# A change to a kernel

A Trainium2 kernel in Tile for eight cores. Each change is traced through the code before it is run; then its result is given, and at the end why.

## The inputs

From the reference program:

~~~python
kernel_name = 'mk_cond_resid_d1_seqx_r2_324d77'
_drawn_inputs = setup_float32
def setup_float32(seed: int=0):
    np.random.seed(seed)
    _w = jnp.asarray
    def _rec_inputs():
        import jax
        import jax.numpy as jnp
        _rk = jax.random.key(0)
        x = 7.22e-05 + 1 * jax.random.normal(jax.random.fold_in(_rk, 1), (16, 512, 1024), jnp.float32)
        _lenS = 512 - jax.random.randint(jax.random.fold_in(_rk, 7), (16,), 0, max(1, 512 // 4) + 1, jnp.int32)
        _lenS2 = 512 - jax.random.randint(jax.random.fold_in(_rk, 8), (16,), 0, max(1, 512 // 4) + 1, jnp.int32)
        cond_2048 = jax.random.bernoulli(jax.random.fold_in(_rk, 11), 0.5063, (16, 1024)).astype(jnp.float32)
        return (x, cond_2048)
    x, cond_2048 = _rec_inputs()
    def _L0_cond_setup():
        import jax, jax.numpy as jnp
        import numpy as np
        NH = 8
        NEG = -1e+30
        key = jax.random.key(0)
        k1, k2, k3, k4 = jax.random.split(key, 4)
        B, D, T = (4, 512, 1024)
        x = jax.random.normal(k1, (B, D, T), dtype=jnp.float32)
        mask = jax.random.randint(k2, (B, T), 0, 2).astype(jnp.float32)
        lim = float(np.sqrt(6.0 / (D + D)))
        Wq = jax.random.uniform(k3, (D, D), dtype=jnp.float32, minval=-lim, maxval=lim)
        Wo = jax.random.uniform(k4, (D, D), dtype=jnp.float32, minval=-lim, maxval=lim)
        return {'x': x, 'mask': mask, 'Wq': Wq, 'Wo': Wo}
    _L0_cond_all = _L0_cond_setup()
    _L0_cond_in = {k: v for k, v in _L0_cond_all.items() if k in ('Wq', 'Wo')}
    del _L0_cond_all
    return {'x': x, 'cond_2048': cond_2048, 'L0_cond_Wq': _L0_cond_in['Wq'], 'L0_cond_Wo': _L0_cond_in['Wo']}
def setup_float32(seed=0):
    import zlib
    import numpy as np
    out = dict(_drawn_inputs(seed))
    spreads = {}
    factors = {}
    for name, (base, spread) in spreads.items():
        noise = np.random.default_rng([zlib.crc32(name.encode()), seed]).standard_normal(out[name].shape)
        drawn = base * np.exp(spread * noise) if base else spread * noise
        out[name] = jnp.asarray(drawn.astype(out[name].dtype))
    for name, factor in factors.items():
        out[name] = (out[name] * factor).astype(out[name].dtype)
    return out
def setup_inputs():
    return {k: jnp.asarray(v).astype(jnp.bfloat16) for k, v in setup_float32(0).items()}
~~~

## The kernel

This version passes the check below.

~~~python
import numpy as np
from concourse import mybir
from concourse.libnrt import get_dma_mask_from_physical, logical_to_physical_core_id
BF = mybir.dt.bfloat16
F16 = mybir.dt.float16
F32 = mybir.dt.float32
I32 = mybir.dt.int32
U16 = mybir.dt.uint16
U32 = mybir.dt.uint32
AF = mybir.ActivationFunctionType
ALU = mybir.AluOpType
AX = mybir.AxisListType
ET = mybir.EngineType
NB = 2
H = 8
DK = 64
D = 512
T = 1024
NS = 576
NSG = 641
MCOL = NSG
UCOL = 0
SCALE = 0.125
QC = [[(0, 192), (192, 256), (448, 128)], [(0, 192), (192, 192), (384, 192)]]
TC = [[(0, 304), (304, 464), (768, 256)], [(0, 304), (304, 352), (656, 368)]]
TG = [[306, 468, 258], [306, 354, 372]]
NSW = 128
def input_shard_spec():
    return {
        "x": (("core_a", "core_b", "hbm"), None, None),
        "cond_2048": (("core_a", "core_b", "hbm"), None),
    }
def _consts():
    p = np.arange(128)
    cols = {}
    parts = []
    at = 0
    def put(name, a):
        nonlocal at
        a = np.asarray(a, dtype=np.float32)
        cols[name] = (at, at + a.shape[1])
        parts.append(a)
        at += a.shape[1]
    put("ident", np.eye(128))
    put("upper", (p[:, None] < p[None, :]))
    put("half", np.stack([np.broadcast_to(((p % 16) // 8 == h)[None, :], (128, 128)) for h in range(2)], 1).reshape(128, 256))
    put("sel", np.stack([(p[:, None] == 2 * np.arange(64)[None, :] + h) for h in range(2)], 1).reshape(128, 128))
    put("iota16", np.broadcast_to(np.arange(16)[None], (128, 16)))
    ic = np.concatenate([np.arange(36), np.arange(32, 36), [0]])
    put("iotac", np.broadcast_to(ic[None], (128, 41)))
    put("tval", p[:, None] * 8 + np.arange(8)[None])
    put("slot", np.stack([p, 128 + p, 256 + p, 384 + p, 512 + p % 64], 1))
    return np.concatenate(parts, 1).astype(np.float16), cols
def kernel(tc, ins, outs):
    nc = tc.nc
    out = outs[0]
    x_in, m_in, wq_in, wo_in = ins["x"], ins["cond_2048"], ins["L0_cond_Wq"], ins["L0_cond_Wo"]
    carr, cc_cols = _consts()
    ctab = nc.inline_tensor(carr)
    from contextlib import ExitStack
    es = ExitStack()
    with es:
        recvp = es.enter_context(tc.sbuf_pool(name="recv", bufs=1))
        cp = es.enter_context(tc.sbuf_pool(name="const", bufs=1))
        wp = es.enter_context(tc.sbuf_pool(name="work", bufs=1))
        xp = es.enter_context(tc.sbuf_pool(name="xi", bufs=5))
        bp = es.enter_context(tc.sbuf_pool(name="batch", bufs=2))
        pp = es.enter_context(tc.sbuf_pool(name="probs", bufs=4))
        ps_s = es.enter_context(tc.psum_pool(name="ps_s", bufs=2))
        ps_v = es.enter_context(tc.psum_pool(name="ps_v", bufs=2))
        ps_m = es.enter_context(tc.psum_pool(name="ps_m", bufs=2))
        NCH = NB * 6
        w0, w1, w2 = (2 * t for _, t in TC[0])
        early = [recvp.tile([128, 7 * (w0 + w1)], BF, name=f"early{pr}") for pr in range(2)]
        late = [recvp.tile([128, 7 * w2], BF, name=f"late{pr}") for pr in range(2)]
        next0 = [recvp.tile([128, 7 * 2 * TC[1][0][1]], BF, name=f"next{pr}") for pr in range(2)]
        def slots(tile, at, w):
            return tile[:, 7 * at:7 * (at + w)].rearrange("p (r w) -> p r w", r=7)
        recv = [slots(early[pr], 0, w0) for pr in range(2)] + [slots(early[pr], w0, w1) for pr in range(2)] + [slots(late[pr], 0, w2) for pr in range(2)]
        recv += [slots(next0[pr], 0, 2 * TC[1][0][1]) for pr in range(2)]
        n1, n2 = (2 * TC[1][c][1] for c in (1, 2))
        recv += [slots(early[pr], 0, n1) for pr in range(2)] + [slots(early[pr], n1, n2) for pr in range(2)]
        mk = cp.tile([128, NB, 8], BF, name="mk")
        ct = cp.tile([128, carr.shape[1]], F16, name="ct")
        xs = [wp.tile([128, 4, T], BF, name=f"x{b}") for b in range(NB)]
        wq = xp.tile([128, 4, D], BF, name="wq", tag="xi")
        wo = xp.tile([128, 4, D], BF, name="wo", tag="xi")
        with tc.manual_schedule(engines={ET.SP}):
            nc.sync.dma_start(out=mk[:], in_=m_in.rearrange("b (p j) -> p b j", j=8))
            nc.sync.dma_start(out=ct[:], in_=ctab[:, :])
            for pr in range(2):
                nc.sync.dma_start(out=xs[0][:, 2 * pr:2 * pr + 2], in_=x_in[0, 256 * pr:256 * (pr + 1), :].rearrange("(a p) t -> p a t", p=128))
                nc.sync.dma_start(out=wq[:, :, 256 * pr:256 * pr + 256], in_=wq_in.rearrange("(a p) i -> p a i", p=128)[:, :, 256 * pr:256 * pr + 256])
            for pr in range(2):
                nc.sync.dma_start(out=xs[1][:, 2 * pr:2 * pr + 2], in_=x_in[1, 256 * pr:256 * (pr + 1), :].rearrange("(a p) t -> p a t", p=128))
            nc.sync.dma_start(out=wo[:], in_=wo_in.rearrange("(a p) i -> p a i", p=128))
        def cst(name, lo=0, hi=None):
            a, b = cc_cols[name]
            return ct[:, a + lo:(b if hi is None else a + hi)]
        junk = cp.tile([128, 128], BF, name="junk")
        nc.vector.memset(junk[:].bitcast(U32), 0)
        one8 = cp.tile([128, 8], F32, name="one8")
        nc.vector.memset(one8[:], 1.0)
        onem = cp.tile([128, 128], F16, name="onem")
        nc.vector.memset(onem[:], 1.0)
        ident = cp.tile([128, 128], BF, name="ident")
        wqT = cp.tile([128, 4, D], BF, name="wqT")
        woT = cp.tile([128, 4, D], BF, name="woT")
        V = [wp.tile([128, 5, 4, 130], BF, name=f"V{b}") for b in range(NB)]
        qT = [wp.tile([128, 4, NS], BF, name=f"qT{b}") for b in range(NB)]
        oc = [wp.tile([128, 2, NS + 1, 2], BF, name=f"oc{b}") for b in range(NB)]
        def clear_pads(b):
            nc.gpsimd.memset(V[b][:, 4].rearrange("p a b -> p (a b)").bitcast(U32), 0)
        def warm(n):
            for _ in range(n):
                wt = ps_v.tile([128, 512], F32, name="wt", tag="pv")
                nc.tensor.matmul(wt[:], lhsT=junk[:, 0:128], rhs=junk[:].unsqueeze(1).to_broadcast([128, 4, 128]), start=True, stop=True)
        cs = cp.tile([128, NB, 8], F16, name="cs")
        rowtot = cp.tile([128, NB], F16, name="rowtot")
        offs = cp.tile([128, 2, NB], F32, name="offs")
        vi = cp.tile([128, NB, 8], I32, name="vi")
        ab = cp.tile([128, 2, NB, 8], I32, name="ab")
        abf = cp.tile([128, 2, NB, 8], F16, name="abf")
        tm = cp.tile([128, NB, 8], F16, name="tm")
        gidx = [cp.tile([128, 41], U16, name=f"gidx{b}") for b in range(NB)]
        uidx = [[cp.tile([128, -(-TG[b][c] // 16)], U16, name=f"uidx{b}_{c}") for c in range(3)] for b in range(NB)]
        valid = cp.tile([128, NB, 5], F32, name="valid")
        vm = cp.tile([128, NB, 8], F16, name="vm")
        def number_slots():
            for b in range(NB):
                nc.vector.tensor_tensor_scan(out=cs[:, b], data0=one8[:], data1=mk[:, b], initial=0.0, op0=ALU.mult, op1=ALU.add)
            nc.vector.tensor_copy(out=rowtot[:], in_=cs[:, :, 7])
            off = ps_m.tile([128, 2, NB], F32, name="off", tag="m")
            nc.tensor.matmul(off[:, 0], lhsT=cst("upper"), rhs=rowtot[:], start=True, stop=True)
            nc.tensor.matmul(off[:, 1], lhsT=onem[:], rhs=rowtot[:], start=True, stop=True)
            nc.vector.tensor_tensor(out=tm[:], in0=mk[:], in1=cst("tval").unsqueeze(1).to_broadcast([128, NB, 8]), op=ALU.mult)
            nc.vector.tensor_copy(out=ident[:], in_=cst("ident"))
            nc.vector.tensor_copy(out=offs[:], in_=off[:])
            nc.vector.scalar_tensor_tensor(out=vi[:], in0=cs[:], scalar=-1.0, in1=offs[:, 0].unsqueeze(2).to_broadcast([128, NB, 8]), op0=ALU.add, op1=ALU.add)
            nc.vector.tensor_scalar(out=ab[:, 0], in0=vi[:], scalar1=4, scalar2=None, op0=ALU.arith_shift_right)
            nc.vector.tensor_scalar(out=ab[:, 1], in0=vi[:], scalar1=15, scalar2=None, op0=ALU.bitwise_and)
            nc.vector.tensor_copy(out=abf[:], in_=ab[:])
        bmr = [cp.tile([128, 8, 8, 16], F16, name=f"bmr{b}") for b in range(NB)]
        am = [cp.tile([128, 8, 41], F16, name=f"am{b}") for b in range(NB)]
        um = [cp.tile([128, 2, 128], F16, name=f"um{b}") for b in range(NB)]
        def gather_digits(b):
            bm = cp.tile([128, 8, 16], F16, name=f"bm{b}")
            nc.vector.tensor_tensor(out=bm[:], in0=cst("iota16").unsqueeze(1).to_broadcast([128, 8, 16]), in1=abf[:, 1, b].unsqueeze(2).to_broadcast([128, 8, 16]), op=ALU.is_equal)
            nc.vector.tensor_tensor(out=am[b][:], in0=cst("iotac").unsqueeze(1).to_broadcast([128, 8, 41]), in1=abf[:, 0, b].unsqueeze(2).to_broadcast([128, 8, 41]), op=ALU.is_equal)
            nc.vector.tensor_tensor(out=bm[:], in0=bm[:], in1=tm[:, b].unsqueeze(2).to_broadcast([128, 8, 16]), op=ALU.mult)
            nc.vector.tensor_copy(out=bmr[b][:], in_=bm[:].unsqueeze(2).to_broadcast([128, 8, 8, 16]))
        def gather_index_sum(b, gp):
            for j in range(8):
                nc.tensor.matmul(gp, lhsT=bmr[b][:, j].rearrange("p a c -> p (a c)"), rhs=am[b][:, j], start=j == 0, stop=j == 7)
        def output_digits(b):
            nc.vector.scalar_tensor_tensor(out=vm[:, b], in0=vi[:, b], scalar=1.0, in1=mk[:, b], op0=ALU.add, op1=ALU.mult)
            for h in range(2):
                nc.vector.tensor_tensor(out=um[b][:, h].rearrange("p (a j) -> p a j", j=8), in0=vm[:, b].unsqueeze(1).to_broadcast([128, 16, 8]), in1=cst("half", 128 * h, 128 * h + 128).rearrange("p (a j) -> p a j", j=8), op=ALU.mult)
        def gather_index_store(b, gp):
            nc.vector.tensor_copy(out=gidx[b][:], in_=gp)
        def output_index_sum(b, up):
            for h in range(2):
                nc.tensor.matmul(up, lhsT=um[b][:, h], rhs=cst("sel", 64 * h, 64 * h + 64), start=h == 0, stop=h == 1)
        def output_index_store(b, up):
            for c in range(3):
                w = uidx[b][c].shape[1]
                lo = TC[b][c][0] // 16
                top = float(QC[b][c][0] + QC[b][c][1])
                m = min(w, 64 - lo)
                if m < w:
                    nc.vector.memset(uidx[b][c][:], 0)
                nc.vector.tensor_scalar_min(out=uidx[b][c][:, 0:m], in0=up[:, lo:lo + m], scalar1=top)
        def transpose_weight(src, dst, its, acts):
            for it in its:
                tp = ps_m.tile([128, D], BF, name="tp", tag="m")
                for ot in range(4):
                    nc.tensor.transpose(tp[:, 128 * ot:128 * (ot + 1)], src[:, ot, 128 * it:128 * (it + 1)], ident[:])
                if it in acts:
                    nc.scalar.copy(out=dst[:, it], in_=tp[:])
                else:
                    nc.vector.tensor_copy(out=dst[:, it], in_=tp[:])
        xc = [None] * NB
        xsum = [cp.tile([128, 4], F32, name=f"xsum{b}") for b in range(NB)]
        xi = {}
        def interleave(b, dt, act):
            pr, e = dt // 2, dt % 2
            if e == 0:
                xi[b, pr] = xp.tile([128, T, 2], BF, name="xi", tag="xi")
            if act:
                nc.scalar.activation(out=xi[b, pr][:, :, e], in_=xs[b][:, dt], func=AF.Copy, accum_out=xsum[b][:, dt:dt + 1])
            else:
                nc.vector.tensor_scalar(out=xi[b, pr][:, :, e], in0=xs[b][:, dt], scalar1=1.0, scalar2=None, op0=ALU.mult, op1=ALU.add, accum_out=xsum[b][:, dt:dt + 1])
        def gather_x_slot(b):
            xc[b] = bp.tile([128, 2, NSG + 1, 2], BF, name="xc")
        def gather_x(b, pr):
            nc.gpsimd.indirect_copy(
                out=xc[b][:, pr, 0:NSG, :].bitcast(U32).rearrange("p a b -> p (a b)"),
                data=xi[b, pr][:].bitcast(U32).rearrange("p a b -> p (a b)"),
                idxs=gidx[b][:, 0:41], i_know_this_is_slow=True)
        def mark_valid(b):
            nc.vector.tensor_scalar(out=valid[:, b], in0=cst("slot"), scalar1=offs[:, 1, b:b + 1], scalar2=None, op0=ALU.is_lt)
        def valid_columns(b):
            nc.gpsimd.tensor_copy(out=V[b][:, 0:4, :, 0:130:129], in_=valid[:, b, 0:4].unsqueeze(2).unsqueeze(3).to_broadcast([128, 4, 4, 2]))
            for e in range(2):
                r = slice(64 * e, 64 * e + 64)
                nc.gpsimd.tensor_copy(out=V[b][r, 4, :, 129 * e:129 * e + 1], in_=valid[r, b, 4:5].unsqueeze(1).to_broadcast([64, 4, 1]))
        def vproj(b, vp, st, dts):
            for dt in dts:
                nc.tensor.matmul(vp, lhsT=xc[b][:, dt // 2, 128 * st:128 * (st + 1), dt % 2], rhs=wqT[:, dt], start=dt == 0, stop=dt == 3)
        def vstore(b, vp, st, act):
            v3 = vp.rearrange("p (h d) -> p h d", h=4)
            vld = valid[:, b, st:st + 1]
            if st < 4:
                if act:
                    nc.scalar.activation(out=V[b][:, st, :, 1:129], in_=v3, func=AF.Copy, scale=vld)
                else:
                    nc.vector.tensor_scalar(out=V[b][:, st, :, 1:129], in0=v3, scalar1=vld, scalar2=None, op0=ALU.mult)
            else:
                for e in range(2):
                    r = slice(64 * e, 64 * e + 64)
                    nc.vector.tensor_scalar(out=V[b][r, st, :, 1 + 64 * e:65 + 64 * e], in0=v3[r, :, 64 * e:64 * e + 64], scalar1=vld[r], scalar2=None, op0=ALU.mult)
        def transpose_q(b, hp, act):
            tp = ps_m.tile([128, 640], BF, name="tq", tag="m")
            for st in range(5):
                nc.tensor.transpose(tp[:, 128 * st:128 * (st + 1)], V[b][:, st, hp, 1:129], ident[:])
            if act and hp % 2 == 0:
                nc.scalar.copy(out=qT[b][:, hp, 0:512], in_=tp[:, 0:512])
            else:
                nc.vector.tensor_copy(out=qT[b][:, hp, 0:512], in_=tp[:, 0:512])
            nc.vector.tensor_copy(out=qT[b][0:64, hp, 512:576], in_=tp[0:64, 512:576])
            nc.vector.tensor_copy(out=qT[b][64:128, hp, 512:576], in_=tp[64:128, 576:640])
        def mean_column(b):
            for pr in range(2):
                nc.vector.tensor_scalar_mul(out=xc[b][:, pr, MCOL, :], in0=xsum[b][:, 2 * pr:2 * pr + 2], scalar1=1.0 / T)
        def uniform_sum(b, qm):
            for mt in range(4):
                for dt in range(4):
                    nc.tensor.matmul(qm[:, mt:mt + 1], lhsT=wqT[:, dt, 128 * mt:128 * (mt + 1)], rhs=xc[b][:, dt // 2, MCOL, dt % 2:dt % 2 + 1], start=dt == 0, stop=dt == 3)
        def uniform_rows(s, qm):
            s.ctxT = bp.tile([128, 4, s.qn + 1], BF, name="ctxTu", tag="ctxT")
            nc.vector.tensor_copy(out=s.ctxT[:, :, UCOL], in_=qm)
        class Chunk:
            def __init__(s, b, c):
                s.b, s.c = b, c
                s.q0, s.qn = QC[b][c]
                s.nt = -(-s.qn // 128)
                s.at = [ti * (s.qn - 128) for ti in range(s.nt)]
                s.kpt = min(4, 512 // s.qn)
                s.u = 1 if c == 0 else 0
                s.P = {}
                s.g = {}
                s.y = {}
                s.ctxT = None
            def units(s):
                u = [(s, hp, k0) for hp in range(4) for k0 in range(0, 4, s.kpt)]
                u.insert(2 if s.c == 0 else 0, (s, -1, 0))
                return u
        def fill(u):
            s, hp, k0 = u
            b, q0, qn = s.b, s.q0, s.qn
            sp = ps_s.tile([128, 2, 512], F32, name="s", tag="s")
            if hp < 0:
                for h, e in ((0, 0), (2, 1), (1, 0), (3, 1), (2, 0), (0, 1), (3, 0), (1, 1)):
                    r = slice(64 * e, 64 * e + 64)
                    nc.tensor.matmul(sp[r, h // 2, (h % 2) * qn:(h % 2 + 1) * qn], lhsT=qT[b][r, h, 512:576], rhs=qT[b][r, h, q0:q0 + qn], start=True, stop=True)
                P = pp.tile([128, 4, qn], BF, name="P4", bufs=2)
                nc.scalar.activation(out=P[:].rearrange("p (a b) q -> p a (b q)", a=2), in_=sp[:, :, 0:2 * qn], func=AF.Exp, scale=SCALE)
                s.P4 = P
            else:
                for kt in range(s.kpt):
                    for e in range(2):
                        r = slice(64 * e, 64 * e + 64)
                        nc.tensor.matmul(sp[:, e, kt * qn:(kt + 1) * qn], lhsT=qT[b][r, hp, 128 * (k0 + kt):128 * (k0 + kt + 1)], rhs=qT[b][r, hp, q0:q0 + qn], start=True, stop=True)
                P = pp.tile([128, 2, s.kpt, qn], BF, name="P", tag="P")
                nc.scalar.activation(out=P[:].rearrange("p e k q -> p e (k q)"), in_=sp[:, :, 0:s.kpt * qn], func=AF.Exp, scale=SCALE)
                s.P[hp, k0] = P
        def pv(s, hp):
            b = s.b
            o2 = ps_v.tile([128, 2, 130], F32, name="pv", tag="pv")
            s.cn = getattr(s, "cn", {})
            cn = s.cn[hp] = bp.tile([128, 2, 2, DK], BF, name="cn")
            rc = bp.tile([128, 2, 2], F32, name="rc")
            nt, w = s.nt, 128
            for ti in range(nt):
                o = s.at[ti]
                for e in range(2):
                    for kt in range(5):
                        src = s.P[hp, kt // s.kpt * s.kpt][:, e, kt % s.kpt, o:o + w] if kt < 4 else s.P4[:, hp, o:o + w]
                        nc.tensor.matmul(o2[0:w, ti, 65 * e:65 * e + 65], lhsT=src, rhs=V[b][:, kt, hp, 65 * e:65 * e + 65], start=kt == 0, stop=kt == 4)
            nc.vector.reciprocal(rc[0:w, 0:nt], o2[0:w, 0:nt, 0:130:129])
            nc.vector.tensor_tensor(out=cn[0:w, 0:nt], in0=o2[0:w, 0:nt, 1:129].rearrange("p t (e d) -> p t e d", e=2), in1=rc[0:w, 0:nt].unsqueeze(3).to_broadcast([w, nt, 2, DK]), op=ALU.mult)
        def tail(s, hp):
            if s.ctxT is None:
                s.ctxT = bp.tile([128, 4, s.qn], BF, name="ctxT", tag=f"ctxT")
            tp = ps_m.tile([128, s.qn], BF, name="tc", tag="m")
            for ti in range(s.nt):
                nc.tensor.transpose(tp[:, s.at[ti]:s.at[ti] + 128], s.cn[hp][:, ti].rearrange("p e d -> p (e d)"), ident[:])
            nc.vector.tensor_copy(out=s.ctxT[:, hp, s.u:], in_=tp[:])
        def wo_proj(s, pr):
            b, c, q0, qn = s.b, s.c, s.q0, s.qn
            t0, tw = TC[b][c]
            op = ps_m.tile([128, 2, qn + s.u], F32, name="op", tag="m")
            for e in range(2):
                for hp in range(4):
                    nc.tensor.matmul(op[:, e], lhsT=woT[:, hp, 256 * pr + 128 * e:256 * pr + 128 * e + 128], rhs=s.ctxT[:, hp], start=hp == 0, stop=hp == 3)
            nc.vector.tensor_copy(out=oc[b][:, pr, 1 + q0 - s.u:1 + q0 + qn, :].rearrange("p q e -> p e q"), in_=op[:])
            g = bp.tile([128, TG[b][c], 2], BF, name=f"g{b}{c}", tag="g", bufs=2)
            nc.gpsimd.indirect_copy(
                out=g[:].bitcast(U32).rearrange("p a b -> p (a b)"),
                data=oc[b][:, pr, 0:1 + q0 + qn].bitcast(U32).rearrange("p a b -> p (a b)"),
                idxs=uidx[b][c][:], i_know_this_is_slow=True)
            s.g[pr] = g
        def finish(s, pr, parts):
            b, c = s.b, s.c
            t0, tw = TC[b][c]
            y = s.y.get(pr)
            if y is None:
                y = s.y[pr] = bp.tile([128, 2, tw], BF, name=f"y{b}{c}", tag="y", bufs=3)
            for a in parts:
                eng = nc.vector if pr == 0 else nc.gpsimd
                eng.tensor_tensor(out=y[:, a], in0=xs[b][:, 2 * pr + a, t0:t0 + tw], in1=s.g[pr][:, 0:tw, a], op=ALU.add)
            if parts[-1] == 1:
                ship((s.b * 3 + s.c) * 2 + pr, s.b, s.c, pr, y)
        def out_view(core, b, c, pr):
            t0, tw = TC[b][c]
            return out[core * NB + b].rearrange("(a p) t -> p a t", p=128)[:, 2 * pr:2 * pr + 2, t0:t0 + tw]
        link = [None, None]
        links = es.enter_context(ExitStack())
        def open_link(n, ks):
            links.close()
            link[0] = links.enter_context(tc.collective(replica_groups=[list(range(8))], shared_outs=[recv[k] for k in ks], sems=7 * len(ks), stream=f"s{n}"))
            link[1] = ks[0]
        def ship(k, b, c, pr, y):
            yf = y[:].rearrange("p a t -> p (a t)")
            cc, sems = link[0], link[0].sems[7 * (k - link[1]):7 * (k - link[1]) + 7]
            for arm in tc.SwitchCoreId([ET.Pool, ET.SP], n=NSW):
                me = arm.logical % 8
                root = logical_to_physical_core_id(arm.logical - me, arm.node_id_4)
                if me == 0:
                    cc.wait_entry_barrier(synchronizes=[])
                    nc.sync.dma_start(out=out_view(0, b, c, pr), in_=y[:])
                    for r in range(1, 8):
                        ph = logical_to_physical_core_id(arm.logical + r, arm.node_id_4)
                        cc.wait_inc(sems[r - 1], bin(get_dma_mask_from_physical(ph, root)).count("1"), acquire=[recv[k][:, r - 1]])
                        nc.sync.dma_start(out=out_view(r, b, c, pr), in_=recv[k][:, r - 1].rearrange("p (a t) -> p a t", a=2))
                else:
                    mask = get_dma_mask_from_physical(int(arm) % 128, root)
                    cc.remote_dma(recv[k][:, me - 1], yf, remote_sem=sems[me - 1], pid=root % 8, routing_id=arm.pa.rid, dma_engine_mask=mask)
        with tc.manual_schedule(engines={ET.PE, ET.DVE, ET.Activation, ET.Pool}):
            clear_pads(0)
            open_link(0, range(8))
            warm(6)
            number_slots()
            warm(8)
            gather_digits(0)
            gp = ps_m.tile([128, 41], F32, name="gp", tag="m")
            gather_index_sum(0, gp[:])
            gather_index_store(0, gp[:])
            interleave(0, 0, True)
            interleave(0, 1, True)
            gather_x_slot(0)
            gather_x(0, 0)
            transpose_weight(wq, wqT, (0, 1), (1,))
            interleave(0, 2, True)
            interleave(0, 3, False)
            gather_x(0, 1)
            for b in range(NB):
                mark_valid(b)
                if b == 1:
                    clear_pads(1)
                valid_columns(b)
            warm(5)
            chunks = [Chunk(b, c) for b in range(NB) for c in range(3)]
            units = [u for s in chunks for u in s.units()]
            va = [ps_s.tile([128, 2, 512], F32, name="s", tag="s") for _ in range(2)]
            vps = [va[st // 2][:, st % 2] for st in range(4)]
            gather_digits(1)
            for b in range(NB):
                output_digits(b)
            vproj(0, vps[0], 0, (0, 1))
            transpose_weight(wq, wqT, (2,), (2,))
            vproj(0, vps[1], 1, (0, 1))
            transpose_weight(wq, wqT, (3,), ())
            v4 = ps_m.tile([128, D], F32, name="vp", tag="m")
            vps.append(v4[:])
            for st in range(2, 5):
                vproj(0, vps[st], st, (0, 1))
            misc = ps_v.tile([128, 256], F32, name="misc", tag="pv")
            gp, ups, qmp = misc[:, 0:41], [misc[:, 64 + 64 * b:128 + 64 * b] for b in range(NB)], misc[:, 192:196]
            gather_index_sum(1, gp)
            interleave(1, 0, True)
            interleave(1, 1, False)
            gather_index_store(1, gp)
            mean_column(0)
            gather_x_slot(1)
            gather_x(1, 0)
            interleave(1, 2, True)
            interleave(1, 3, False)
            gather_x(1, 1)
            for st in range(5):
                vproj(0, vps[st], st, (2, 3))
            for b in range(NB):
                output_index_sum(b, ups[b])
            uniform_sum(0, qmp)
            for st in range(5):
                vstore(0, vps[st], st, st in (0, 2, 3))
            vq = ps_v.tile([128, 512], F32, name="vq", tag="pv")
            vproj(1, vq[:], 0, (0, 1))
            extra = {}
            def place(i, f):
                extra.setdefault(i, []).append(f)
            for hp in range(4):
                transpose_q(0, hp, True)
            uniform_rows(chunks[0], qmp)
            for b in range(NB):
                output_index_store(b, ups[b])
            fill(units[0])
            vproj(1, vq[:], 0, (2, 3))
            vstore(1, vq[:], 0, False)
            def vpiece(st):
                vp = ps_m.tile([128, D], F32, name="vp", tag="m")
                vproj(1, vp[:], st, range(4))
                vstore(1, vp[:], st, False)
            def uniform1():
                qp = ps_m.tile([128, 8], F32, name="qp", tag="m")
                uniform_sum(1, qp[:, 0:4])
                uniform_rows(chunks[3], qp[:, 0:4])
            place(1, lambda: transpose_weight(wo, woT, (0, 1), ()))
            place(3, lambda: transpose_weight(wo, woT, (2, 3), ()))
            for st in range(1, 5):
                place(5 + 2 * st, lambda st=st: vpiece(st))
            place(5, lambda: mean_column(1))
            for hp, at in enumerate((20, 22, 22, 23)):
                place(at, lambda hp=hp: transpose_q(1, hp, False))
            place(25, uniform1)
            later, after, soon = {}, {}, {}
            done = set()
            for i, (s, hp, k0) in enumerate(units):
                if 0 < i + 1 < len(units):
                    fill(units[i + 1])
                for f in soon.pop(i, []):
                    f()
                for f in extra.pop(i, []):
                    f()
                for f in after.pop(i, []):
                    f()
                for f in later.pop(i, []):
                    f()
                if hp >= 0 and k0 + s.kpt >= 4:
                    ok = max(i, units.index((s, -1, 0)))
                    after.setdefault(ok + 1, []).append(lambda s=s, h=hp: pv(s, h))
                    later.setdefault(ok + 3, []).append(lambda s=s, h=hp: tail(s, h))
                    if hp == 3:
                        later.setdefault(ok + 4, []).append(lambda s=s: wo_proj(s, 0))
                        later.setdefault(ok + 4, []).append(lambda s=s: wo_proj(s, 1))
                        soon.setdefault(ok + 5, []).append(lambda s=s: finish(s, 0, (0, 1)))
                        soon.setdefault(ok + 5, []).append(lambda s=s: finish(s, 1, (0, 1)))
                        if s.b == 1 and s.c < 2:
                            later.setdefault(ok + 7, []).append(lambda k=8 + 2 * s.c: open_link(k, (k, k + 1)))
            for i in sorted(after):
                for f in after[i]:
                    f()
            for i in sorted(set(later) | set(soon)):
                for f in soon.get(i, []) + later.get(i, []):
                    f()
~~~

## The check

Each version is built for the chip and then run in the instruction-level simulator with its race detector on. The run must end, and the outputs must be finite and agree with the reference within bounds. A version can fail by a data race, a semaphore race, a deadlock, NaN or inf, wrong values, a read of memory that it has not written, or a refusal by the build. The simulator fills memory that was never written with NaN and refuses most reads of bytes that still belong to an earlier tile. Tile gives a tile its slot at its first write; tiles of one tag take their slots in the order in which the code first writes them, while other ready work may be reordered; a deadlock over slots is found when the kernel is built. The race detector takes semaphore waits and drains, with what follows from them, as order. Queue order serves between TensorE's matmuls and transposes, except in the row-tile case below; on another engine it does not order a compute instruction's write after an earlier compute instruction's read, whatever the distance. It also counts as data races, when nothing orders them, two engines on one PSUM bank and 32-partition quadrant, reads included; two matmuls from different row tiles of one tiling mode into one bank and quadrant; and two Pool instructions in which different Q7 cores both read or both write the same 16 partitions, the cores being counted from each operand's start partition. A wait on an engine's compute instruction covers its earlier compute instructions. Most reads of SBUF or PSUM bytes last written under another tensor's name are refused, padding included.

## Change 1, to the kernel above

~~~diff
--- before.py
+++ after.py
@@ -21,6 +21,9 @@
 MCOL = NSG
 UCOL = 0
 SCALE = 0.125
+NEG = -1e30
+NRC = NB * 3 * 4
+TINY = 1e-30
 QC = [[(0, 192), (192, 256), (448, 128)], [(0, 192), (192, 192), (384, 192)]]
 TC = [[(0, 304), (304, 464), (768, 256)], [(0, 304), (304, 352), (656, 368)]]
 TG = [[306, 468, 258], [306, 354, 372]]
@@ -49,8 +52,109 @@
     ic = np.concatenate([np.arange(36), np.arange(32, 36), [0]])
     put("iotac", np.broadcast_to(ic[None], (128, 41)))
     put("tval", p[:, None] * 8 + np.arange(8)[None])
+    lim = np.zeros((128, NB, 8))
+    for b in range(NB):
+        for c, (t0, tw) in enumerate(TC[b]):
+            t = p[:, None] * 8 + np.arange(8)[None]
+            lim[:, b][(t >= t0) & (t < t0 + tw)] = QC[b][c][0] + QC[b][c][1]
+    put("limit", lim.reshape(128, NB * 8))
     put("slot", np.stack([p, 128 + p, 256 + p, 384 + p, 512 + p % 64], 1))
     return np.concatenate(parts, 1).astype(np.float16), cols
+def dense(tc, nc, m_in, xs, wqT, woT, ident, early, slots, open_link, link, links, out):
+    HT = T // 2
+    land = [slots(early[pr], 0, 2 * HT) for pr in range(2)]
+    def view(core, b, half, pr):
+        return out[core * NB + b].rearrange("(a p) t -> p a t", p=128)[:, 2 * pr:2 * pr + 2, half * HT:(half + 1) * HT]
+    def send(b, half, y):
+        open_link(f"d{b}{half}", (0, 1), land)
+        cc = link[0]
+        for pr in range(2):
+            sems = cc.sems[7 * pr:7 * pr + 7]
+            for arm in tc.SwitchCoreId([ET.Pool, ET.SP], n=NSW):
+                me = arm.logical % 8
+                root = logical_to_physical_core_id(arm.logical - me, arm.node_id_4)
+                if me == 0:
+                    cc.wait_entry_barrier(synchronizes=[])
+                    nc.sync.dma_start(out=view(0, b, half, pr), in_=y[pr][:])
+                    for r in range(1, 8):
+                        ph = logical_to_physical_core_id(arm.logical + r, arm.node_id_4)
+                        cc.wait_inc(sems[r - 1], bin(get_dma_mask_from_physical(ph, root)).count("1"), acquire=[land[pr][:, r - 1]])
+                        nc.sync.dma_start(out=view(r, b, half, pr), in_=land[pr][:, r - 1].rearrange("p (a t) -> p a t", a=2))
+                else:
+                    mask = get_dma_mask_from_physical(int(arm) % 128, root)
+                    cc.remote_dma(land[pr][:, me - 1], y[pr][:].rearrange("p a t -> p (a t)"), remote_sem=sems[me - 1], pid=root % 8, routing_id=arm.pa.rid, dma_engine_mask=mask)
+    with tc.sbuf_pool(name="dense", bufs=1) as dp, tc.sbuf_pool(name="dense2", bufs=2) as d2, tc.psum_pool(name="dps", bufs=2) as ps:
+        ones = dp.tile([1, 128], BF, name="d_ones")
+        nc.vector.memset(ones[:], 1.0)
+        for b in range(NB):
+            mrow = dp.tile([1, T], BF, name="d_mrow")
+            mcol = dp.tile([128, 8], BF, name="d_mcol")
+            nc.sync.dma_start(out=mrow[:], in_=m_in[b:b + 1, :])
+            nc.sync.dma_start(out=mcol[:], in_=m_in[b].rearrange("(a p) -> p a", p=128))
+            rmask = dp.tile([128, 8], F32, name="d_rmask")
+            nc.vector.tensor_copy(out=rmask[:], in_=mcol[:])
+            cm = dp.tile([128, T], F32, name="d_cm")
+            for i in range(2):
+                mp = ps.tile([128, 512], F32, name="d_mp", tag="a")
+                nc.tensor.matmul(mp[:], lhsT=ones[:], rhs=mrow[:, 512 * i:512 * i + 512], start=True, stop=True)
+                nc.vector.tensor_copy(out=cm[:, 512 * i:512 * i + 512], in_=mp[:])
+            bias = dp.tile([128, T], F32, name="d_bias")
+            nc.vector.tensor_scalar(out=bias[:], in0=cm[:], scalar1=1.0, scalar2=-NEG, op0=ALU.subtract, op1=ALU.mult)
+            qd = dp.tile([128, 4, T], BF, name="d_q")
+            vd = dp.tile([128, 8, D], BF, name="d_v")
+            for hp in range(4):
+                for i in range(2):
+                    qp = ps.tile([128, 512], F32, name="d_qp", tag="a")
+                    for dt in range(4):
+                        nc.tensor.matmul(qp[:], lhsT=wqT[:, dt, 128 * hp:128 * hp + 128], rhs=xs[b][:, dt, 512 * i:512 * i + 512], start=dt == 0, stop=dt == 3)
+                    nc.vector.tensor_copy(out=qd[:, hp, 512 * i:512 * i + 512], in_=qp[:])
+            for tt in range(8):
+                vp = ps.tile([128, 512], F32, name="d_vp", tag="a")
+                for dt in range(4):
+                    nc.tensor.matmul(vp[:], lhsT=xs[b][:, dt, 128 * tt:128 * tt + 128], rhs=wqT[:, dt], start=dt == 0, stop=dt == 3)
+                nc.vector.tensor_copy(out=vd[:, tt], in_=vp[:])
+            for qt in range(8):
+                if qt % 4 == 0:
+                    y = [d2.tile([128, 2, HT], BF, name=f"d_y{pr}") for pr in range(2)]
+                ctx = d2.tile([128, D], BF, name="d_ctx")
+                for h in range(H):
+                    r = slice(64 * (h % 2), 64 * (h % 2) + 64)
+                    sp = ps.tile([128, 2, 512], F32, name="d_s", tag="s")
+                    for i in range(2):
+                        nc.tensor.matmul(sp[:, i], lhsT=qd[r, h // 2, 128 * qt:128 * qt + 128], rhs=qd[r, h // 2, 512 * i:512 * i + 512], start=True, stop=True)
+                    L = d2.tile([128, T], F32, name="d_L")
+                    nc.vector.scalar_tensor_tensor(out=L[:], in0=sp[:].rearrange("p a k -> p (a k)"), scalar=0.125, in1=cm[:], op0=ALU.mult, op1=ALU.mult)
+                    nc.vector.tensor_tensor(out=L[:], in0=L[:], in1=bias[:], op=ALU.add)
+                    nc.vector.tensor_scalar(out=L[:], in0=L[:], scalar1=rmask[:, qt:qt + 1], scalar2=None, op0=ALU.mult)
+                    mx = d2.tile([128, 3], F32, name="d_mx")
+                    nc.vector.reduce_max(out=mx[:, 0:1], in_=L[:], axis=AX.X)
+                    nc.vector.tensor_scalar_mul(out=mx[:, 1:2], in0=mx[:, 0:1], scalar1=-1.0)
+                    P = d2.tile([128, T], BF, name="d_P")
+                    nc.scalar.activation(out=P[:], in_=L[:], func=AF.Exp, bias=mx[:, 1:2], accum_out=mx[:, 2:3])
+                    tp = ps.tile([128, 8, 128], BF, name="d_tp", tag="t")
+                    for kt in range(8):
+                        nc.tensor.transpose(tp[:, kt], P[:, 128 * kt:128 * kt + 128], ident[:])
+                    PT = d2.tile([128, 8, 128], BF, name="d_PT")
+                    nc.scalar.copy(out=PT[:], in_=tp[:])
+                    cx = ps.tile([128, 512], F32, name="d_cx", tag="a")
+                    for kt in range(8):
+                        nc.tensor.matmul(cx[:, 0:64], lhsT=PT[:, kt], rhs=vd[:, kt, 64 * h:64 * h + 64], start=kt == 0, stop=kt == 7)
+                    rs = d2.tile([128, 1], F32, name="d_rs")
+                    nc.vector.reciprocal(rs[:], mx[:, 2:3])
+                    nc.vector.tensor_scalar(out=ctx[:, 64 * h:64 * h + 64], in0=cx[:, 0:64], scalar1=rs[:], scalar2=None, op0=ALU.mult)
+                tp = ps.tile([128, 8, 128], BF, name="d_tp", tag="t")
+                for hp in range(4):
+                    nc.tensor.transpose(tp[:, hp], ctx[:, 128 * hp:128 * hp + 128], ident[:])
+                cT = d2.tile([128, 4, 128], BF, name="d_cT")
+                nc.scalar.copy(out=cT[:], in_=tp[:, 0:4])
+                for mt in range(4):
+                    op = ps.tile([128, 512], F32, name="d_op", tag="a")
+                    for hp in range(4):
+                        nc.tensor.matmul(op[:, 0:128], lhsT=woT[:, hp, 128 * mt:128 * mt + 128], rhs=cT[:, hp], start=hp == 0, stop=hp == 3)
+                    nc.vector.tensor_tensor(out=y[mt // 2][:, mt % 2, 128 * (qt % 4):128 * (qt % 4) + 128], in0=op[:, 0:128], in1=xs[b][:, mt, 128 * qt:128 * qt + 128], op=ALU.add)
+                if qt % 4 == 3:
+                    send(b, qt // 4, y)
+        links.close()
 def kernel(tc, ins, outs):
     nc = tc.nc
     out = outs[0]
@@ -62,13 +166,14 @@
     with es:
         recvp = es.enter_context(tc.sbuf_pool(name="recv", bufs=1))
         cp = es.enter_context(tc.sbuf_pool(name="const", bufs=1))
-        wp = es.enter_context(tc.sbuf_pool(name="work", bufs=1))
-        xp = es.enter_context(tc.sbuf_pool(name="xi", bufs=5))
-        bp = es.enter_context(tc.sbuf_pool(name="batch", bufs=2))
-        pp = es.enter_context(tc.sbuf_pool(name="probs", bufs=4))
-        ps_s = es.enter_context(tc.psum_pool(name="ps_s", bufs=2))
-        ps_v = es.enter_context(tc.psum_pool(name="ps_v", bufs=2))
-        ps_m = es.enter_context(tc.psum_pool(name="ps_m", bufs=2))
+        fast = es.enter_context(ExitStack())
+        wp = fast.enter_context(tc.sbuf_pool(name="work", bufs=1))
+        xp = fast.enter_context(tc.sbuf_pool(name="xi", bufs=5))
+        bp = fast.enter_context(tc.sbuf_pool(name="batch", bufs=2))
+        pp = fast.enter_context(tc.sbuf_pool(name="probs", bufs=4))
+        ps_s = fast.enter_context(tc.psum_pool(name="ps_s", bufs=2))
+        ps_v = fast.enter_context(tc.psum_pool(name="ps_v", bufs=2))
+        ps_m = fast.enter_context(tc.psum_pool(name="ps_m", bufs=2))
         NCH = NB * 6
         w0, w1, w2 = (2 * t for _, t in TC[0])
         early = [recvp.tile([128, 7 * (w0 + w1)], BF, name=f"early{pr}") for pr in range(2)]
@@ -82,7 +187,7 @@
         recv += [slots(early[pr], 0, n1) for pr in range(2)] + [slots(early[pr], n1, n2) for pr in range(2)]
         mk = cp.tile([128, NB, 8], BF, name="mk")
         ct = cp.tile([128, carr.shape[1]], F16, name="ct")
-        xs = [wp.tile([128, 4, T], BF, name=f"x{b}") for b in range(NB)]
+        xs = [cp.tile([128, 4, T], BF, name=f"x{b}") for b in range(NB)]
         wq = xp.tile([128, 4, D], BF, name="wq", tag="xi")
         wo = xp.tile([128, 4, D], BF, name="wo", tag="xi")
         with tc.manual_schedule(engines={ET.SP}):
@@ -115,6 +220,9 @@
             for _ in range(n):
                 wt = ps_v.tile([128, 512], F32, name="wt", tag="pv")
                 nc.tensor.matmul(wt[:], lhsT=junk[:, 0:128], rhs=junk[:].unsqueeze(1).to_broadcast([128, 4, 128]), start=True, stop=True)
+        rcs = cp.tile([128, NRC, 2, 2], F32, name="rcs")
+        nc.gpsimd.memset(rcs[:], 1.0)
+        goods = cp.tile([128, NRC * 4 + 2 * NB * 8], F16, name="goods")
         cs = cp.tile([128, NB, 8], F16, name="cs")
         rowtot = cp.tile([128, NB], F16, name="rowtot")
         offs = cp.tile([128, 2, NB], F32, name="offs")
@@ -154,6 +262,11 @@
                 nc.tensor.matmul(gp, lhsT=bmr[b][:, j].rearrange("p a c -> p (a c)"), rhs=am[b][:, j], start=j == 0, stop=j == 7)
         def output_digits(b):
             nc.vector.scalar_tensor_tensor(out=vm[:, b], in0=vi[:, b], scalar=1.0, in1=mk[:, b], op0=ALU.add, op1=ALU.mult)
+            g0 = NRC * 4 + 16 * b
+            nc.gpsimd.tensor_tensor(out=goods[:, g0:g0 + 8], in0=cst("limit", 8 * b, 8 * b + 8), in1=vm[:, b], op=ALU.is_ge)
+            mm = cp.tile([128, 8], F32, name=f"mm{b}")
+            nc.gpsimd.tensor_tensor(out=mm[:], in0=mk[:, b], in1=mk[:, b], op=ALU.mult)
+            nc.gpsimd.tensor_tensor(out=goods[:, g0 + 8:g0 + 16], in0=mm[:], in1=mk[:, b], op=ALU.is_equal)
             for h in range(2):
                 nc.vector.tensor_tensor(out=um[b][:, h].rearrange("p (a j) -> p a j", j=8), in0=vm[:, b].unsqueeze(1).to_broadcast([128, 16, 8]), in1=cst("half", 128 * h, 128 * h + 128).rearrange("p (a j) -> p a j", j=8), op=ALU.mult)
         def gather_index_store(b, gp):
@@ -279,7 +392,7 @@
             o2 = ps_v.tile([128, 2, 130], F32, name="pv", tag="pv")
             s.cn = getattr(s, "cn", {})
             cn = s.cn[hp] = bp.tile([128, 2, 2, DK], BF, name="cn")
-            rc = bp.tile([128, 2, 2], F32, name="rc")
+            rc = rcs[:, (b * 3 + s.c) * 4 + hp]
             nt, w = s.nt, 128
             for ti in range(nt):
                 o = s.at[ti]
@@ -287,8 +400,8 @@
                     for kt in range(5):
                         src = s.P[hp, kt // s.kpt * s.kpt][:, e, kt % s.kpt, o:o + w] if kt < 4 else s.P4[:, hp, o:o + w]
                         nc.tensor.matmul(o2[0:w, ti, 65 * e:65 * e + 65], lhsT=src, rhs=V[b][:, kt, hp, 65 * e:65 * e + 65], start=kt == 0, stop=kt == 4)
-            nc.vector.reciprocal(rc[0:w, 0:nt], o2[0:w, 0:nt, 0:130:129])
-            nc.vector.tensor_tensor(out=cn[0:w, 0:nt], in0=o2[0:w, 0:nt, 1:129].rearrange("p t (e d) -> p t e d", e=2), in1=rc[0:w, 0:nt].unsqueeze(3).to_broadcast([w, nt, 2, DK]), op=ALU.mult)
+            nc.vector.reciprocal(rc[:, 0:nt], o2[0:w, 0:nt, 0:130:129])
+            nc.vector.tensor_tensor(out=cn[0:w, 0:nt], in0=o2[0:w, 0:nt, 1:129].rearrange("p t (e d) -> p t e d", e=2), in1=rc[:, 0:nt].unsqueeze(3).to_broadcast([w, nt, 2, DK]), op=ALU.mult)
         def tail(s, hp):
             if s.ctxT is None:
                 s.ctxT = bp.tile([128, 4, s.qn], BF, name="ctxT", tag=f"ctxT")
@@ -326,9 +439,9 @@
             return out[core * NB + b].rearrange("(a p) t -> p a t", p=128)[:, 2 * pr:2 * pr + 2, t0:t0 + tw]
         link = [None, None]
         links = es.enter_context(ExitStack())
-        def open_link(n, ks):
+        def open_link(n, ks, land=None):
             links.close()
-            link[0] = links.enter_context(tc.collective(replica_groups=[list(range(8))], shared_outs=[recv[k] for k in ks], sems=7 * len(ks), stream=f"s{n}"))
+            link[0] = links.enter_context(tc.collective(replica_groups=[list(range(8))], shared_outs=[recv[k] for k in ks] if land is None else land, sems=7 * len(ks), stream=f"s{n}"))
             link[1] = ks[0]
         def ship(k, b, c, pr, y):
             yf = y[:].rearrange("p a t -> p (a t)")
@@ -463,3 +576,25 @@
             for i in sorted(set(later) | set(soon)):
                 for f in soon.get(i, []) + later.get(i, []):
                     f()
+            nc.vector.tensor_scalar(out=goods[:, 0:NRC * 4], in0=rcs[:].rearrange("p n t e -> p (n t e)"), scalar1=TINY, scalar2=None, op0=ALU.is_ge)
+            count = cp.tile([128, 1], F32, name="count")
+            nc.vector.reduce_sum(out=count[:], in_=goods[:], axis=AX.X)
+            count16 = cp.tile([128, 1], F16, name="count16")
+            nc.vector.tensor_copy(out=count16[:], in_=count[:])
+            total = ps_m.tile([128, 1], F32, name="total", tag="m")
+            nc.tensor.matmul(total[:], lhsT=onem[:], rhs=count16[:], start=True, stop=True)
+            bad = cp.tile([128, 1], F32, name="bad")
+            nc.vector.tensor_scalar(out=bad[:], in0=total[:], scalar1=float(128 * goods.shape[1]), scalar2=None, op0=ALU.is_lt)
+        links.close()
+        bads = cp.tile([128, 8, 1], F32, name="bads")
+        with tc.collective(replica_groups=[list(range(8))], shared_outs=[bads[:]], sems=1, stream="bad") as cb:
+            inc = cb.remote_dma_broadcast_einops(bads[:], bad[:], remote_sem=cb.sems[0], repeat="R p f -> S p R f")
+            cb.wait_inc(cb.sems[0], inc, acquire=[bads[:]])
+        anybad = cp.tile([128, 1], F32, name="anybad")
+        nc.vector.reduce_sum(out=anybad[:], in_=bads[:].rearrange("p r f -> p (r f)"), axis=AX.X)
+        anyi = cp.tile([128, 1], I32, name="anyi")
+        nc.vector.tensor_copy(out=anyi[:], in_=anybad[:])
+        fast.close()
+        flag = nc.values_load(anyi[0:1, 0:1], min_val=0, max_val=8)
+        with tc.If(flag > 0):
+            dense(tc, nc, m_in, xs, wqT, woT, ident, early, slots, open_link, link, links, out)
~~~

### Trace

1. Hunks in order.
 - Constants `NEG`, `NRC = NB * 3 * 4` = 24, `TINY`.
 - `_consts` adds a 16-column `limit` before `slot`.
 - New `dense`: pools `dense`, `dense2`, `dps`, with collectives `d{b}{half}` landing in `early`.
 - Work and PSUM pools go under `fast`; `xs` moves from `wp` to `cp`.
 - New `rcs` [128,24,2,2] F32 and `goods` [128,128] F16.
 - `output_digits` gains three Pool instructions per batch, with tile `mm{b}`.
 - `pv` writes `rcs` instead of the rotating `rc`.
 - `open_link` gains `land`.
 - The end gains a count, a broadcast of `bad`, a load of the flag and `tc.If`.

2. `limit` and the column table. `lim` is [128,2,8]; the reshape gives [128,16], so `cst("limit", 8*b, 8*b+8)` is [128,8]. Token 0 of batch 0 gets 192, token 304 gets 448, token 1023 gets 576. For batch 1 the values are 192, 384, 576. All are integers below 2048, exact in F16. `slot` shifts by 16 columns, but `cols` carries its place. `ct` is sized by `carr.shape[1]`, now 726 columns.

3. Is every `goods` column written before `reduce_sum`? The width is 96 + 32 = 128. The final `tensor_scalar` writes 0:96. For b=0 the Pool writes 96:104 and 104:112; for b=1, 112:120 and 120:128. The cover is exact. All three writers use the same tile, and Tile orders the DVE reduction behind the Pool writes.

4. Do the added Pool instructions stall the queue? They follow `valid_columns(1)` and precede `gather_x(1, 0)`. The first reads `vm[:, b]`, written by DVE in the same `output_digits` just before. DVE's preceding work is `gather_digits(1)`, `mark_valid` and `interleave(0, 3)`, none of which needs a later Pool instruction. No cycle arises. `mm{b}` is written by Pool and read by Pool from the same start partition, so each core reads its own 16 partitions. All operands are in SBUF, which the Pool rule on PSUM requires. The Trainium skill does not list which comparisons Pool accepts in a `tensor_tensor`; a small refusal risk stays open.

5. The reciprocal. `rc = rcs[:, n]` is [128,2,2], n from 0 to 23: first chunk hp 0 gives 0, chunk (1,0) hp 0 gives 12, the last gives 23. `rc[:, 0:nt]` is [128,nt,2], and `o2[0:w, 0:nt, 0:130:129]` with w=128 is the same. Every QC width has nt at most 2; width 128 has nt=1, and its second pair keeps the 1.0 from `nc.gpsimd.memset(rcs[:], 1.0)`. The memset precedes DVE's writes in trace order and Tile waits on it. Distinct n occupy distinct bytes, so nothing is overwritten before `cn` is computed.

6. Would the flag be raised for the given inputs? The mask is 0 or 1, so mask squared equals mask. `limit >= vm` needs the running count within each chunk's top. With probability 0.506 the expected counts at 304, 768, 1024 are about 154, 389, 518, against 192, 448, 576; at 656 about 332 against 384. Deviations there are about 9 to 16, so the limits sit several deviations away. `output_index_store` already clips at the same tops, so an exceedance would also have given the fast path wrong rows. The reciprocal: scores are |q|²/8, with q variance about 2 and 64 dimensions, so about 16 and perhaps 30 at most. The reciprocals stay far above `TINY`. Invalid query slots have q=0, exp(0)=1, and a finite positive sum. All goods are 1.

7. The count. Each partition sums 128 ones; 128 is exact in `count16`. `onem` is [128,128] F16, so `total` is 16384 on every partition, in F32 PSUM. `float(128 * goods.shape[1])` is 16384, and `is_lt` gives 0. `reduce_sum` writes F32, so no low-precision accumulation. `total` takes a slot of tag "m" after the last `wo_proj`, whose reader is earlier on DVE. No cycle there.

8. The broadcast. `bad` [128,1] goes to `bads` [128,8,1], one column per sender, and `cb.wait_inc(..., acquire=[bads[:]])` precedes the reduction. Each core's wait uses the count `inc` returned by the same call. Could a peer's write land before entry? No line shows a fault. All eight columns are acquired before `anybad`. `anyi` is 0 as I32, inside `max_val=8`, and every core gets the same sum, so all cores take one branch.

9. Closing pools. `links.close()` precedes `fast.close()`, so the last collective ends before `y` and PSUM are released. `xs`, `wqT`, `woT`, `ident` lie in `cp` and `early` in `recv`, which remain open for `dense`. `wq` and `wo` are in `xp`, but `dense` does not use them.

10. Does space suffice? On the fast side xs only moves between pools, and growth is about 1 KiB. Summing the pools: recv 74,368, const about 19,500 without xs, xs 16,384, work about 28,900, xi 20,480, batch about 24,800, probs 12,288, near 196,700 of about 212,992. It fits with over 15 KiB to spare. `dense`: recv and const with xs come to about 111,000; `dense` about 27,000 and `dense2` about 28,800. PSUM in `dps`: tag "a" one bank, "s" two, "t" 8·128·2 = 2 KiB one bank, times two bufs is 8 banks. Exactly full, with the three old PSUM pools closed first.

11. Is `dense` legal to build, though it is skipped at run time? `land` uses 7·1024 columns of the 7·1536 in `early`. Every matmul output is at most 512 F32 in one bank. The score reader takes one PSUM operand and one SBUF operand `cm`. Transposes give BF output for BF input. `y` survives four qt trips with two bufs, and no tag has more than two live tiles. Head parity puts K=64 row tiles at partitions 0 and 64; consecutive heads use the two "s" slots, and reuse waits on DVE's read. `m_in[b].rearrange("(a p) -> p a", p=128)` steps 256 bytes in its last dim: 1024 two-byte descriptors. The DMA page calls that slow, not illegal. Whether the builder demands an explicit permission is not on the page.

12. The collective inside `tc.If`: `open_link` closes the previous one, and `links.close()` ends the last one inside `dense`, so entry and exit stay in the branch. How the builder treats `SwitchCoreId` inside `tc.If` is not shown.

13. Weighing. No line gives a race, unwritten read or wrong value; the main path computes what it computed before and the flag is zero. The riskiest new access is the cross-core read of `bads`, closed by `cb.wait_inc(cb.sems[0], inc, acquire=[bads[:]])`. What remains is a refusal by the builder over the Pool comparisons, the strided mask load, or collectives within the conditional. A pass is the forecast.

Verdict before the run: it passes the check (chance of passing: 70 in 100).

### Result

The version was refused by the build.

~~~text
AssertionError: tensor_tensor on nc.gpsimd: is_ge with in0 dt.float16, in1 dt.float16 and out dt.float16 has no Pool-engine datapath: with a floating-point out the Pool engine runs only pow, or add, subtract and mult on floating-point inputs (neuron-cc: NCC_IBIR766 "the Pool engine only supports pow/add/subtract/mult for float TensorTensor", or NCC_IXCG966 / NCC_IXCG083 when in0 is a 32- or 64-bit integer); use nc.vector.tensor_tensor
~~~

## Trying a fix

Step 4 of the trace left this open: whether Pool accepts comparisons. The message names the first line, `is_ge` of the `limit` columns and `vm[:, b]`, all float16. The `is_equal` line, with F32 and BF inputs and an F16 out, breaks the same rule. Both comparisons need DVE; the `mult` between them is a permitted Pool operation and stays.

~~~diff
--- before.py
+++ after.py
@@ -264,8 +264,8 @@
             nc.vector.scalar_tensor_tensor(out=vm[:, b], in0=vi[:, b], scalar=1.0, in1=mk[:, b], op0=ALU.add, op1=ALU.mult)
             g0 = NRC * 4 + 16 * b
-            nc.gpsimd.tensor_tensor(out=goods[:, g0:g0 + 8], in0=cst("limit", 8 * b, 8 * b + 8), in1=vm[:, b], op=ALU.is_ge)
+            nc.vector.tensor_tensor(out=goods[:, g0:g0 + 8], in0=cst("limit", 8 * b, 8 * b + 8), in1=vm[:, b], op=ALU.is_ge)
             mm = cp.tile([128, 8], F32, name=f"mm{b}")
             nc.gpsimd.tensor_tensor(out=mm[:], in0=mk[:, b], in1=mk[:, b], op=ALU.mult)
-            nc.gpsimd.tensor_tensor(out=goods[:, g0 + 8:g0 + 16], in0=mm[:], in1=mk[:, b], op=ALU.is_equal)
+            nc.vector.tensor_tensor(out=goods[:, g0 + 8:g0 + 16], in0=mm[:], in1=mk[:, b], op=ALU.is_equal)
             for h in range(2):
                 nc.vector.tensor_tensor(out=um[b][:, h].rearrange("p (a j) -> p a j", j=8), in0=vm[:, b].unsqueeze(1).to_broadcast([128, 16, 8]), in1=cst("half", 128 * h, 128 * h + 128).rearrange("p (a j) -> p a j", j=8), op=ALU.mult)
~~~

DVE already runs `is_equal` between tensors in `gather_digits`, so both comparisons have a datapath there. The new DVE wait on the Pool product `mm` closes no cycle: the Pool work before it needs only earlier DVE instructions. No tile or byte count changes. The strided mask load, the collectives inside the conditional and the broadcast of `bad` were not reached by the failed build and may still be refused or race. Chance of passing: 60 in 100.

The patched version passed the check.

The run confirms that DVE takes both comparisons; the patched version was not run on a chip, and with the flag at zero `dense` was built, not executed. The patch cures the fault. The forecast's "needs only earlier DVE instructions" is false: `gather_x(0, 0)` also needs `nc.scalar.activation` in `interleave`, though no cycle follows. DVE now waits for `mm`, which Pool computes behind both batch 0 gathers; with that product on `nc.vector` this wait would not be needed.

## Why change 1 failed

The rule comes from the message: in a `tensor_tensor` with a floating-point output, Pool runs only `pow`, or add, subtract and mult on floating-point inputs. A comparison is none of these. Before the change the code kept to it: the one `tensor_tensor` that Pool ran, in `finish`, is an `ALU.add`, and every comparison was issued on `nc.vector`.

On a chip. The build refuses this version, so no program exists and nothing reaches a chip.

The trace in hindsight. Step 4 reached the deciding calls, settled that their operands lie in SBUF, and left the operation itself as "a small refusal risk stays open". Step 13 again listed "the Pool comparisons" among the remaining risks, yet still forecast a pass. The risk was named but set too low. The unchanged code gave only a hint, since its comparisons all avoid Pool; the rule itself stands in the message.

Step 6 erred in a number: `Wq` is uniform within sqrt(6/1024), so an entry has variance 2/1024 and q, a sum over 512 of them with x of variance 1, has variance about 1, not 2. The score of a token with itself is then about 8, not 16; the conclusion that the reciprocals stay far above `TINY` stands.

Steps 8 and 13 also erred: they leaned on `cb.wait_inc` as if it waited. By default that call executes nothing; what waits is the later read of `bads`, named in `acquire=[bads[:]]`, by `reduce_sum`. The conclusion that the read is covered stands, and the patched version passed with these lines unchanged.

To carry over. When a change puts a `tensor_tensor` on Pool, check its operation against the output and input dtypes, not just its memory: the message allows a floating-point output only for `pow`, or for add, subtract and mult on floating-point inputs, so with such an output comparisons such as `is_ge` are refused.
